# A change to a kernel

A Trainium2 kernel in raw Bass. Each change is traced through the code before it is run; then its result is given, and at the end why.

## The inputs

The reference program's inputs, by name, type and shape:

~~~text
x: float32 [50000, 128]
src: int32 [25000]
dst: int32 [25000]
edge_attr_64: float32 [25000, 64]
L0_gnn_W1_l: float32 [128, 128]
L0_gnn_W1_r: float32 [128, 128]
L0_gnn_b1: float32 [128]
L0_gnn_W2_l: float32 [128, 128]
L0_gnn_W2_r: float32 [128, 128]
L0_gnn_b2: float32 [128]
L1_gnn_W_neigh1: float32 [128, 128]
L1_gnn_b_neigh1: float32 [128]
L1_gnn_W_self1: float32 [128, 128]
L1_gnn_b_self1: float32 [128]
L1_gnn_W_neigh2: float32 [128, 128]
L1_gnn_b_neigh2: float32 [128]
L1_gnn_W_self2: float32 [128, 128]
L1_gnn_b_self2: float32 [128]
L2_gnn_W1_l: float32 [128, 128]
L2_gnn_W1_r: float32 [128, 128]
L2_gnn_b1: float32 [128]
L2_gnn_W2_l: float32 [128, 128]
L2_gnn_W2_r: float32 [128, 128]
L2_gnn_b2: float32 [128]
L3_gnn_W1: float32 [320, 128]
L3_gnn_b1: float32 [128]
L3_gnn_W2: float32 [128, 128]
L3_gnn_b2: float32 [128]
L3_gnn_Wg: float32 [256, 128]
L3_gnn_bg: float32 [128]
L3_gnn_Wt: float32 [256, 128]
L3_gnn_bt: float32 [128]
L3_gnn_gamma: float32 [128]
L3_gnn_beta: float32 [128]
~~~

## The kernel

This version passes the check below. Parts that the changes do not touch are left out, as marked.

~~~python
from contextlib import ExitStack
import concourse.bass as bass
from concourse import mybir
F32 = mybir.dt.float32
BF16 = mybir.dt.bfloat16
I32 = mybir.dt.int32
ALU = mybir.AluOpType
ACT = mybir.ActivationFunctionType
AX_X = mybir.AxisListType.X
P = 128
N, D, E, DE = 50000, 128, 25000, 64
TILES = 3
GN = TILES * P
NG = -(-N // GN)
NP = NG * GN
WIN = GN // 2
HALF = WIN // TILES
NW = 2 * NG
# ... lines 19 to 21 left out
EPAD = EP + 2 * P
CH = 4
NEG = EP // P // CH
# ... lines 25 to 30 stand in the diff
           "L1_gnn_W_neigh1", "L1_gnn_W_self1", "L1_gnn_W_neigh2", "L1_gnn_W_self2",
           "L2_gnn_W1_l", "L2_gnn_W1_r", "L2_gnn_W2_l", "L2_gnn_W2_r",
           "W1_src", "W1_dst", "W1_edge", "L3_gnn_W2", "Wg_self", "Wt_self", "Wg_agg", "Wt_agg"]
BIASES = ["L0_gnn_b1", "L0_gnn_b2", "L1_gnn_b_neigh1", "L1_gnn_b_neigh2", "L2_gnn_b1", "L2_gnn_b2",
          "L3_gnn_b2", "L3_gnn_bg", "L3_gnn_bt",
          "L1_gnn_b_self1", "L1_gnn_b_self2", "L3_gnn_gamma", "L3_gnn_beta"]
NB = 9
class Count:
    def __init__(self, sem, unit=1, start=0):
        self.sem, self.unit, self.base = sem, unit, start
class Group:
    def __init__(self, eng, it, c, kept):
        self.eng, self.it, self.c, self.kept = eng, it, c, kept
# ... lines 44 to 51 left out
    def turn(self):
        return self.c % 2
    @property
    def number(self):
        return self.c if self.it is None else self.it * SLOTS + self.c
    def exists(self, n=NG):
        return self.it is not None or 0 <= self.c < n
    def value(self, unit, const):
        if self.it is None:
            return const
        if (unit, const) not in self.kept:
            self.kept[unit, const] = self.eng.snap(self.it * unit + const)
        return self.kept[unit, const]
    def wait(self, count, ago=0):
        const = count.base + count.unit * (self.c + 1 - ago)
        self.eng.wait_ge(count.sem, self.value(SLOTS * count.unit, const))
    def wait_slot(self, counts, ago=0):
        count = counts[self.slot]
        const = count.base + count.unit * (self.c // SLOTS + 1 - ago)
        self.eng.wait_ge(count.sem, self.value(count.unit, const))
def each_group(eng, n, ahead, step, behind=0):
    from_loop, loops = -(-behind // SLOTS), (n - ahead) // SLOTS
    for c in range(SLOTS * from_loop):
        step(Group(eng, None, c, {}))
    with eng.Fori(from_loop, loops) as it:
        kept = {}
        for c in range(SLOTS):
            step(Group(eng, it, c, kept))
    for c in range(SLOTS * loops, n + behind):
        step(Group(eng, None, c, {}))
def first(eng, c):
    return Group(eng, None, c, {})
def gnn_kernel(nc, x, src_flat, dst_flat, dst_before, dst_after, edge_cols, edge_attr, weights,
               biases, b1_col, out):
    ctx = ExitStack()
    with ctx:
        def sb(name, shape, dt=F32):
            return ctx.enter_context(nc.sbuf_tensor(name, shape, dt))
        def sem(name):
            return ctx.enter_context(nc.semaphore(name))
        def count(name, start=CREDIT):
            return Count(sem(name), 1, start)
        def ring(name, unit, start=0):
            return [Count(sem(f"{name}{s}"), unit, start) for s in range(SLOTS)]
        h1, x1, h2, x2, h3, x3 = [nc.dram_tensor(n, (NP, D), F32, kind="Internal").ap()
                                  for n in ("h1", "x1", "h2", "x2", "h3", "x3")]
        message_rows = nc.dram_tensor("message_rows", (EPAD, D), F32, kind="Internal").ap()
# ... lines 99 to 102 left out
        bias_conv = sb("bias_conv", [P, 6, GN], BF16)
        bias_edge = sb("bias_edge", [P, CH * P], BF16)
        bias_gate = sb("bias_gate", [P, 2, 2 * P], BF16)
        ident = sb("ident", [P, P])
        ones_row = sb("ones_row", [1, P])
# ... lines 108 to 114 stand in the diff
        t_inv = sb("t_inv", [P, WT * P])
        e_idx = sb("e_idx", [P, NEG * 2 * CH], I32)
        own = sb("own", [P, SLOTS, GN])
        res = sb("res", [P, SLOTS, GN])
        msg = sb("msg", [P, SLOTS, 2, P])
        spread = sb("spread", [P, SLOTS, 2, WIN])
        done = sb("done", [P, SLOTS, GN])
        idx = sb("idx", [P, SLOTS, 2 * CH], I32)
        own_t = sb("own_t", [P, 2, GN])
        agg_t = sb("agg_t", [P, 2, GN])
        squares = sb("squares", [P, 2, GN])
        positive = sb("positive", [P, SLOTS, GN])
        gate = sb("gate", [P, 2, GN])
# ... lines 128 to 136 stand in the diff
        root = sb("root", [P, SLOTS, TILES])
# ... lines 138 to 147 stand in the diff
        hd = sb("hd", [P, SLOTS, CH, P])
        hs_t = sb("hs_t", [P, 2, CH * P])
        hd_t = sb("hd_t", [P, 2, CH * P])
# ... lines 151 to 158 left out
        def b(name):
            k = BIASES.index(name)
            return b_sb[:, k * P:(k + 1) * P]
        def tiles(ap):
            return ap.rearrange("p (t f) -> p t f", t=TILES)
# ... lines 164 to 180 left out
        more_cols = sem("more_cols")
        more_at = sem("more_at")
        more_in = sem("more_in")
# ... lines 184 to 189 stand in the diff
        own_in = ring("own_in", 16)
        res_in = ring("res_in", 16)
        msg_in = ring("msg_in", 32)
# ... lines 193 to 195 left out
        own_turned = count("own_turned")
        own_kept = count("own_kept")
        agg_made = count("agg_made")
        agg_kept_a = count("agg_kept_a")
# ... lines 200 to 202 left out
        relu_done = count("relu_done")
        sq_done = count("sq_done")
        root_done = count("root_done")
        cap_done = count("cap_done")
        rinv_done = count("rinv_done")
        sum_res = count("sum_res")
        stats_done = count("stats_done")
        mv_done = count("mv_done")
        std_done = count("std_done")
        rstd_done = count("rstd_done")
        shift_done = count("shift_done")
        done_v = count("done_v")
        done_a = count("done_a")
        hidden_done = count("hidden_done")
        messages_made = count("messages_made")
        gates_done = count("gates_done")
        diff_done = count("diff_done")
        gated_done = count("gated_done")
# ... lines 221 to 232 stand in the diff
            dict(kind="relu", own=x1, res=None, out=h2, wl="L1_gnn_W_neigh1", wr="L1_gnn_W_self1", bias=2),
            dict(kind="ln", own=h2, res=x1, out=x2, wl="L1_gnn_W_neigh2", wr="L1_gnn_W_self2", bias=3),
            dict(kind="relu", own=x2, res=None, out=h3, wl="L2_gnn_W1_l", wr="L2_gnn_W1_r", bias=4),
            dict(kind="ln", own=h3, res=x2, out=x3, wl="L2_gnn_W2_l", wr="L2_gnn_W2_r", bias=5),
            dict(kind="edge"),
            dict(kind="gate", own=x3, res=None, out=out),
        ]
        NODE = [idx_set, own_turned, own_kept, agg_made, spread_set, out_made]
        UNIT = [agg_kept_a, sq_done, root_done, cap_done, rinv_done]
        NORM = [sum_res, stats_done, mv_done]
        STEPS = {
# ... lines 244 to 262 stand in the diff
            for r, start in ((own_in, 0), (res_in, 0), (msg_in, 0), (hs_in, 0), (out_left, 16)):
                for c in r:
                    c.base = start
            for ph, phase in enumerate(PHASES):
                if ph:
                    eng.wait_ge(phase_done, ph)
                program(phase)
                n = NEG if phase["kind"] == "edge" else NG
                for c in STEPS[phase["kind"]]:
                    c.base += n
                rings = [own_in, out_left, hs_in if phase["kind"] == "edge" else msg_in]
# ... lines 274 to 279 stand in the diff
                :, bass.ds(g.number, 1), :].rearrange("p g f -> p (g f)")
        def last_pieces(table, tile):
            at = (NG - 1) * GN
            whole, rest = divmod(N - at, TILES)
            assert rest
            return ((tile[0:whole, :],
                     table[at:at + whole * TILES, :].rearrange("(p t) f -> p (t f)", t=TILES)),
                    (tile[whole:whole + 1, 0:rest * D],
                     table[at + whole * TILES:N, :].rearrange("(p t) f -> p (t f)", t=rest)))
# ... lines 289 to 296 left out
        x_zero = sb("x_zero", [P, (EPAD - EP) // P * D])
# ... lines 298 to 304 left out
        class Extra:
# ... lines 306 to 329 left out
            def wait(self, *counted):
                eng = self.eng
                item = eng.snap(self.item, min_val=1, max_val=1 << 20)
                values = [eng.snap(item * unit) for _, unit in counted]
                for (one, _), value in zip(counted, values):
                    eng.wait_ge(one, value)
                eng.sem_inc(self.passed, 1)
# ... lines 337 to 386 left out
        def _(sp):
            for tile, source in LOADS:
                sp.dma_start(tile, source).then_inc(loaded, 16)
# ... lines 390 to 398 left out
            for c in out_left:
                sp.sem_inc(c.sem, 16)
            tails = [0]
            def load_pieces(pieces, into):
                (to, source), (to_rest, source_rest) = pieces
                sp.dma_start(to, source).then_inc(tail_in, 16)
# ... lines 405 to 407 left out
            def load(g, table, tile, into):
                if table is x and g.it is None and g.c == NG - 1:
                    load_pieces(last_pieces(x, tile), into)
                else:
                    sp.dma_start(tile, of_group(table, g)).then_inc(into.sem, 16)
            def stores_landed(n):
                for s, c in enumerate(out_left):
# ... lines 415 to 425 stand in the diff
                        load(g, phase["res"], res[:, g.slot, :], res_in[g.slot])
                def step(g):
                    if (g + LEAD).exists():
                        loads(g + LEAD)
                    if (g - late).exists():
                        store(g - late)
                def store(g):
                    g.wait(result)
                    if phase["out"] is out and g.it is None and g.c == NG - 1:
# ... lines 435 to 438 left out
                    else:
                        sp.dma_start(of_group(phase["out"], g), done[:, g.slot, :]) \
                            .then_inc(out_left[g.slot].sem, 16)
                for c in range(LEAD):
                    loads(first(sp, c))
                each_group(sp, NG, LEAD + 1, step, behind=late)
                stores_landed(NG)
            def edge_phase():
                def loads(g):
                    g.wait(own_turned, ago=SLOTS)
                    into = own_in[g.slot]
                    if g.it is None and g.c == NEG - 1:
# ... lines 451 to 458 left out
                def step(g):
                    if (g + LEAD).exists(NEG):
                        loads(g + LEAD)
                    g.wait(done_v)
                    sp.dma_start(of_chunks(message_rows, g), e_out[:, g.slot, :, :]) \
                        .then_inc(out_left[g.slot].sem, 16)
                for c in range(LEAD):
                    loads(first(sp, c))
                each_group(sp, NEG, LEAD + 1, step)
                stores_landed(NEG)
            walk(sp, lambda phase: edge_phase() if phase["kind"] == "edge" else node_phase(phase))
        @block.gpsimd
        def _(pool):
            for c in POOL_COUNTS:
                pool.sem_inc(c.sem, CREDIT)
            pool.iota(pos_i[:, :], pattern=[[1, ROW]], base=0, channel_multiplier=ROW)
            pool.iota(thr_i[:, :], pattern=[[WIN * P, WT]], base=0, channel_multiplier=WIN)
            pool.iota(node_i[:, :], pattern=[[1, TILES], [TILES, HALF]], base=0, channel_multiplier=0)
            pool.iota(edge_i[:, :], pattern=[[1, P]], base=0, channel_multiplier=0)
            pool.iota(base_i[:, :], pattern=[[WIN, NW]], base=0, channel_multiplier=0)
            pool.iota(part_i[:, :], pattern=[[1, 1]], base=0, channel_multiplier=1).then_inc(shaped, 1)
            pool.memset(ident[:, :], 0.0).then_inc(shaped, 1)
            pool.memset(ones_row[:, :], 1.0)
# ... lines 482 to 488 stand in the diff
            pool.wait_ge(shaped, 3)
            pool.affine_select(out=ident[:, :], in_=ident[:, :], compare_op=ALU.not_equal, fill=1.0,
                               base=0, pattern=[[-1, P]], channel_multiplier=1).then_inc(shaped, 1)
            def fetch(into, table, at, bound, counted):
                pool.indirect_dma_start(into, None, table, bass.IndirectOffsetOnAxis(ap=at, axis=0),
                                        bounds_check=bound, oob_is_err=False) \
                    .then_inc(counted, 16)
# ... lines 496 to 506 left out
            def node_phase(phase, extra_rounds):
                table = message_rows if phase["kind"] == "gate" else phase["own"]
                bound = (E if phase["kind"] == "gate" else N) - 1
                def gather(g):
                    g.wait(idx_set)
                    g.wait(agg_made, ago=SLOTS)
                    pool.sem_inc(gathers_begun, 1)
# ... lines 514 to 518 left out
                def fetch_round(r, window):
# ... lines 520 to 524 left out
                    if phase["kind"] == "gate":
                        pool.dma_start(x_msg[:, :], message_rows[bass.ds(at, P), :]).then_inc(more_at, 16)
                        extra.wait((more_at, 48))
                        pool.dma_start(x_src[:, :], src_flat[bass.ds(at, P), :]).then_inc(more_in, 16)
                    else:
# ... lines 530 to 553 stand in the diff
                    g.wait(own_turned, ago=SLOTS)
                    pool.sem_inc(gathers_begun, 1)
# ... lines 556 to 560 left out
                each_group(pool, NEG, 0, gathers)
            walk(pool, lambda phase: edge_phase() if phase["kind"] == "edge" else
                 extra.choose(lambda extra_rounds: node_phase(phase, extra_rounds)))
        @block.scalar
        def _(act):
# ... lines 566 to 571 stand in the diff
                def stage(g):
                    act.activation(idx[:, g.slot, 0:2], table[:, bass.ds(g.number * 2, 2)], ACT.Copy) \
                        .then_inc(idx_set.sem, 1)
                def keep(g):
                    g.wait(own_turned)
                    g.wait(out_made, ago=2)
                    act.activation(own_t[:, g.turn, :], bank[g.turn][:, 0:GN], ACT.Copy).then_inc(own_kept.sem, 1)
                    if kind != "relu":
                        g.wait(agg_made)
                        act.activation(agg_t[:, g.turn, :], bank[2 + g.turn][:, 0:GN], ACT.Copy) \
                            .then_inc(agg_kept_a.sem, 1)
                def relu(g):
                    g.wait(out_made)
                    g.wait_slot(out_left, ago=1)
                    act.activation(done[:, g.slot, :], bank[4 + g.turn][:, 0:GN], ACT.Relu) \
                        .then_inc(relu_done.sem, 1)
                def norms(g):
                    made = bank[4 + g.turn][:, 0:GN]
                    g.wait(out_made)
                    g.wait(done_v if kind == "unit" else sum_res, ago=SLOTS)
                    act.activation(positive[:, g.slot, :], made, ACT.Relu)
                    for t in range(TILES):
                        squared = act.activation(squares[:, g.turn, t * P:(t + 1) * P], made[:, t * P:(t + 1) * P], ACT.Square,
                                                 accum_out=sumsq[:, g.slot, t:t + 1])
                    squared.then_inc(sq_done.sem, 1)
                    g.wait(sq_done)
                    act.activation(root[:, g.slot, :], sumsq[:, g.slot, :], ACT.Sqrt).then_inc(root_done.sem, 1)
                def deviation(g):
                    g.wait(mv_done)
                    act.activation(root_ln[:, g.slot, :], mv[:, g.slot, :, 1], ACT.Sqrt, bias=eps_ln[:, :]) \
                        .then_inc(std_done.sem, 1)
                def gates(g):
                    g.wait(out_made)
                    g.wait(upd_done, ago=2)
                    made = pair[2 + g.turn][:, 0:TILES * 2 * P].rearrange("p (t k f) -> p t k f", t=TILES, k=2)
# ... lines 607 to 621 stand in the diff
                        g.wait(agg_made)
                        stage(g + SLOTS)
# ... lines 624 to 637 stand in the diff
                        .then_inc(idx_set.sem, 1)
                def keep(g):
                    g.wait(own_turned)
                    g.wait(out_made, ago=2)
                    act.activation(hs_t[:, g.turn, :], bank[g.turn], ACT.Copy).then_inc(own_kept.sem, 1)
                def step(g):
                    if (g + 1).exists(NEG):
                        keep(g + 1)
                    if (g + SLOTS).exists(NEG):
                        g.wait(own_turned)
                        stage(g + SLOTS)
                    g.wait(out_made)
                    g.wait(messages_made, ago=2)
                    act.activation(hidden_t[:, g.turn, :], bank[6], ACT.Silu, bias=b1_sb[:, :]) \
                        .then_inc(hidden_done.sem, 1)
                for c in range(SLOTS):
                    stage(first(act, c))
                keep(first(act, 0))
                each_group(act, NEG, SLOTS, step)
            walk(act, lambda phase: edge_phase() if phase["kind"] == "edge" else node_phase(phase))
        @block.tensor
        def _(pe):
            for c in PE_COUNTS:
                pe.sem_inc(c.sem, CREDIT)
# ... lines 662 to 672 left out
            for k in range(4):
                for t in range(WT):
                    source = by_win[:, k, t, :] if k < 3 else win_inv[:, t, :]
# ... lines 676 to 682 left out
            pe.sem_inc(more_used, 1)
            extra = Extra(pe, more_passed_pe)
            def node_phase(phase, extra_rounds):
                kind = phase["kind"]
                def front(g):
                    g.wait_slot(own_in)
                    g.wait(own_kept, ago=2)
# ... lines 690 to 692 left out
                    turned.then_inc(own_turned.sem, 1)
                    g.wait_slot(msg_in)
                    g.wait(spread_set)
                    g.wait(agg_kept_v if kind == "relu" else agg_kept_a, ago=2)
# ... lines 697 to 708 left out
                def convolve(g):
                    g.wait(own_kept)
                    g.wait(agg_kept_v if kind == "relu" else agg_kept_a)
                    g.wait({"relu": relu_done, "unit": sq_done, "unit_ln": sq_done, "ln": sum_res}[kind], ago=2)
# ... lines 713 to 720 left out
                def gates(g):
                    g.wait(own_kept)
                    g.wait(agg_kept_a)
                    g.wait(gates_done, ago=2)
# ... lines 725 to 735 left out
                def step(g):
# ... lines 737 to 741 left out
            def edge_phase():
                def front(g):
                    g.wait_slot(own_in)
                    g.wait_slot(hs_in)
                    g.wait(own_kept, ago=2)
                    g.wait(agg_kept_v, ago=2)
# ... lines 748 to 752 left out
                    turned.then_inc(own_turned.sem, 1)
                def hidden(g):
                    g.wait(own_kept)
                    g.wait(agg_kept_v)
                    g.wait(hidden_done, ago=1)
# ... lines 758 to 761 left out
                def messages(g):
                    g.wait(hidden_done)
                    g.wait(done_v, ago=1)
# ... lines 765 to 770 left out
                def step(g):
# ... lines 772 to 780 left out
        def _(v):
            for c in DVE_COUNTS:
                v.sem_inc(c.sem, CREDIT)
# ... lines 784 to 805 left out
            v.sem_inc(cols_ready, 1)
# ... lines 807 to 848 left out
            for t in range(WT):
                then(v.tensor_scalar(junk[:, :], got_f[:, t, :], thr[:, t:t + 1], None, ALU.is_lt, ALU.add,
                                     accum_out=cnt[:, t:t + 1]))
            then(v.scalar_tensor_tensor(start_f[:, :], row_f[:, :], float(ROW), cnt[:, :], ALU.mult, ALU.add))
            v.tensor_copy(start_i[:, :], start_f[:, :]).then_inc(wins_wanted, 1)
            v.sem_inc(more_cols, 1)
# ... lines 855 to 870 left out
            then(v.tensor_scalar(more_f[:, :], more_i[:, :], -1.0, 0.0, ALU.add, ALU.max))
# ... lines 872 to 879 left out
            def spread_round(r, window):
                extra.wait((more_at, 48))
                v.tensor_tensor(x_local[:, :], x_dst[:, :], win_base[:, bass.ds(window, 1)], ALU.subtract) \
                    .then_inc(more_dst, 1)
                extra.wait((more_dst, 1))
                v.tensor_scalar(x_spread[:, :], node_of_col[:, :], x_local[:, :], x_inv[:, :], ALU.is_equal,
                                ALU.mult).then_inc(more_spread, 1)
# ... lines 887 to 889 left out
            def inc(ins, counted):
                ins.then_inc(counted.sem, 1)
            def node_phase(phase, extra_rounds):
                kind = phase["kind"]
                def build(g, k):
                    if k == 0:
                        g.wait(agg_made, ago=SLOTS)
                    at = bass.ds(g.number * 2 + k, 1)
                    return v.tensor_scalar(spread[:, g.slot, k, :], node_of_col[:, :], t_dst[:, at],
                                           t_inv[:, at], ALU.is_equal, ALU.mult)
                def build_both(g):
                    build(g, 0)
                    inc(build(g, 1), spread_set)
                def keep(g):
                    if kind == "relu":
# ... lines 905 to 915 stand in the diff
                    else:
                        g.wait_slot(res_in)
                    for t in range(TILES):
                        tile = slice(t * P, (t + 1) * P)
                        if kind == "unit":
                            last = v.tensor_scalar(done[:, g.slot, tile], positive[:, g.slot, tile],
                                                   rinv[:, t:t + 1], None, ALU.mult)
                        else:
                            last = v.scalar_tensor_tensor(y_all[:, g.slot, tile], positive[:, g.slot, tile],
# ... lines 925 to 932 stand in the diff
                    g.wait(written)
# ... lines 934 to 948 stand in the diff
                        tile = slice(t * P, (t + 1) * P)
# ... lines 950 to 969 stand in the diff
                        last = v.scalar_tensor_tensor(u[:, tile], u[:, tile], mv_in[:, g.slot, t, 0:1],
                                                      b("L3_gnn_gamma"), ALU.subtract, ALU.mult)
# ... lines 972 to 992 stand in the diff
                        if ahead:
                            build(g + LEAD, 0)
                    def build_second():
                        if ahead:
                            inc(build(g + LEAD, 1), spread_set)
                    if extra_rounds and (g + 1).exists():
                        more(g + 1)
                    if kind == "relu":
                        build_first()
# ... lines 1002 to 1057 stand in the diff
                    g.wait(out_made, ago=2)
                    v.tensor_copy(hd_t[:, g.turn, :], bank[2 + g.turn])
                    inc(v.tensor_copy(ea_t[:, g.turn, :], bank[4 + g.turn][0:DE, :]), agg_kept_v)
                def step(g):
                    if (g + 1).exists(NEG):
                        keep(g + 1)
                    g.wait(messages_made)
                    g.wait_slot(out_left, ago=1)
                    inc(v.tensor_copy(e_out[:, g.slot, :, :].rearrange("p c f -> p (c f)"), bank[7]), done_v)
                keep(first(v, 0))
                each_group(v, NEG, 1, step)
            walk(v, lambda phase: edge_phase() if phase["kind"] == "edge" else
                 extra.choose(lambda extra_rounds: node_phase(phase, extra_rounds)))
def kernel(**inputs):
# ... lines 1072 to 1078 left out
    before = _np.concatenate([_np.full(1, -1, dst.dtype), dst[:EP - 1]])
# ... lines 1080 to 1082 left out
    made = {"W1_src": w1[:D], "W1_dst": w1[D:2 * D],
            "W1_edge": _np.concatenate([w1[2 * D:], _np.zeros((P - DE, D), w1.dtype)]),
            "Wg_self": wg[:D], "Wt_self": wt[:D], "Wg_agg": wg[D:], "Wt_agg": wt[D:]}
# ... lines 1086 to 1105 left out
~~~

## The check

Each version is built for the chip and then run in the instruction-level simulator with its race detector on. The run must end, and the outputs must be finite and agree with the reference within bounds. A version can fail by a data race, a semaphore race, a deadlock, NaN or inf, wrong values, a read of memory that it has not written, or a refusal by the build. The simulator fills memory that was never written with NaN and refuses most reads of bytes that still belong to an earlier tile.

## Change 1, to the kernel above

~~~diff
--- before.py
+++ after.py
@@ -25,6 +25,7 @@
 OUTSIDE = 1 << 20
 SLOTS = 4
 LEAD = 3
+GATE_LAGS = (0, 1, 2, 3, 4)
 LN_EPS, NORM_EPS = 1e-5, 1e-12
 CREDIT = 4
 WEIGHTS = ["L0_gnn_W1_l", "L0_gnn_W1_r", "L0_gnn_W2_l", "L0_gnn_W2_r",
@@ -108,7 +109,7 @@
         ones_b = sb("ones_b", [P, P], BF16)
         node_of_col = sb("node_of_col", [P, WIN])
         eps_ln = sb("eps_ln", [P, 1])
-        minus_half = sb("minus_half", [P, TILES])
+        minus_half = sb("minus_half", [P, 2, TILES])
         t_src = sb("t_src", [P, WT * P])
         t_pos = sb("t_pos", [P, WT * P])
         t_dst = sb("t_dst", [P, WT * P])
@@ -128,9 +129,11 @@
         trans = sb("trans", [P, 2, GN])
         y_all = sb("y", [P, SLOTS, GN])
         u_all = sb("u", [P, SLOTS, GN])
-        hb_all = sb("hb", [P, SLOTS, GN])
+        hb = sb("hb", [P, SLOTS, GN])
         stats_in = sb("stats_in", [P, SLOTS, TILES, 6])
         stats = sb("stats", [P, SLOTS, TILES, 6])
+        sums = sb("sums", [P, SLOTS, TILES])
+        less_mean = sb("less_mean", [P, SLOTS, TILES])
         mv_in = sb("mv_in", [P, SLOTS, TILES, 2])
         mv = sb("mv", [P, SLOTS, TILES, 2])
         sumsq = sb("sumsq", [P, SLOTS, TILES])
@@ -138,10 +141,9 @@
         root_ln = sb("root_ln", [P, SLOTS, TILES])
         capped = sb("capped", [P, TILES])
         rinv = sb("rinv", [P, TILES])
-        rstd_in = sb("rstd_in", [P, SLOTS, TILES])
         rstd = sb("rstd", [P, SLOTS, TILES])
-        vpe_in = sb("vpe_in", [P, SLOTS, TILES])
-        vpe = sb("vpe", [P, SLOTS, TILES])
+        variances = sb("variances", [P, SLOTS, 2, TILES])
+        powers = sb("powers", [P, SLOTS, 2, TILES])
         shift = sb("shift", [P, SLOTS, TILES])
         e_attr = sb("e_attr", [P, SLOTS, CH, DE])
         hs = sb("hs", [P, SLOTS, CH, P])
@@ -184,6 +186,7 @@
         more_dst = sem("more_dst")
         more_spread = sem("more_spread")
         more_passed_pool, more_passed_pe, more_passed_v = [sem(f"more_passed_{e}") for e in ("pool", "pe", "v")]
+        table_in = sem("table_in")
         gathers_begun = sem("gathers_begun")
         more_used = sem("more_used")
         phase_done = sem("phase_done")
@@ -221,12 +224,11 @@
         upd_done = count("upd_done")
         inner_stats = count("inner_stats")
         inner_mean = count("inner_mean")
-        inner_mv = count("inner_mv")
-        outer_mean = count("outer_mean")
-        inner_pow = count("inner_pow")
         beta_done = count("beta_done")
         gamma_done = count("gamma_done")
-        outer_pow = count("outer_pow")
+        mean_done = count("mean_done")
+        variances_set = count("variances_set")
+        powers_done = count("powers_done")
         PHASES = [
             dict(kind="unit", own=x, res=None, out=h1, wl="L0_gnn_W1_l", wr="L0_gnn_W1_r", bias=0),
             dict(kind="unit_ln", own=h1, res=x, out=x1, wl="L0_gnn_W2_l", wr="L0_gnn_W2_r", bias=1),
@@ -244,19 +246,17 @@
             "unit": NODE + UNIT + [done_v],
             "unit_ln": NODE + UNIT + [std_done, rstd_done, done_v] + NORM,
             "relu": NODE + [agg_kept_v, relu_done],
-            "ln": NODE + [agg_kept_a, std_done, rstd_done, done_v] + NORM,
+            "ln": NODE + [agg_kept_a, std_done, rstd_done, shift_done, done_a] + NORM,
             "edge": [idx_set, own_turned, own_kept, agg_kept_v, out_made, hidden_done, messages_made, done_v],
-            "gate": NODE + [agg_kept_a, gates_done, diff_done, gated_done, upd_done, inner_stats,
-                            inner_mean, inner_mv, inner_pow, beta_done, gamma_done, outer_mean,
-                            outer_pow, shift_done, done_a] + NORM,
+            "gate": [],
         }
         ACT_COUNTS = [idx_set, own_kept, agg_kept_a, sq_done, root_done, std_done, relu_done, hidden_done,
                       gates_done, done_a]
         DVE_COUNTS = [spread_set, agg_kept_v, cap_done, rinv_done, sum_res, shift_done,
                       stats_done, mv_done, rstd_done, done_v, diff_done, gated_done, upd_done,
-                      inner_stats, inner_mean, inner_mv, outer_mean, beta_done, gamma_done]
+                      inner_stats, inner_mean, mean_done, variances_set, gamma_done]
         PE_COUNTS = [own_turned, agg_made, out_made, messages_made]
-        POOL_COUNTS = [inner_pow, outer_pow]
+        POOL_COUNTS = [beta_done, powers_done]
         def walk(eng, program):
             for c in ACT_COUNTS + DVE_COUNTS + PE_COUNTS + POOL_COUNTS:
                 c.base = CREDIT
@@ -274,6 +274,9 @@
                 for r in rings + ([res_in] if phase.get("res") is not None else []):
                     for s, c in enumerate(r):
                         c.base += c.unit * len(range(s, n, SLOTS))
+        def both_norms(g):
+            inner, outer = ((g - lag).exists() for lag in GATE_LAGS[1::2])
+            return slice(0 if inner else 1, 2 if outer else 1) if inner or outer else None
         def of_group(table, g):
             rows = table.shape[0] // GN * GN
             return table[0:rows, :].rearrange("(g p t) f -> p g (t f)", p=P, t=TILES)[
@@ -415,11 +418,12 @@
                     sp.wait_ge(c.sem, c.base + c.unit * len(range(s, n, SLOTS)))
                 sp.sem_inc(phase_done, 1)
             def node_phase(phase):
-                last_read = {"gate": beta_done}.get(phase["kind"], own_turned)
-                result, late = {"relu": (relu_done, 0), "unit": (done_v, 1), "unit_ln": (done_v, 2),
-                                "ln": (done_v, 1), "gate": (done_a, 2)}[phase["kind"]]
+                last_reads = [diff_done, beta_done] if phase["kind"] == "gate" else [own_turned]
+                result, late = {"relu": (relu_done, 0), "unit": (done_v, 1), "unit_ln": (done_v, 3),
+                                "ln": (done_a, 2), "gate": (done_a, 4)}[phase["kind"]]
                 def loads(g):
-                    g.wait(last_read, ago=SLOTS)
+                    for last_read in last_reads:
+                        g.wait(last_read, ago=SLOTS)
                     load(g, phase["own"], own[:, g.slot, :], own_in[g.slot])
                     if phase["res"] is not None:
                         g.wait(sum_res, ago=SLOTS)
@@ -482,7 +486,7 @@
             pool.memset(ones_b[:, :], 1.0)
             pool.memset(x_zero[:, :], 0.0)
             pool.memset(eps_ln[:, :], LN_EPS)
-            pool.memset(minus_half[:, :], -0.5)
+            pool.memset(minus_half[:, :, :], -0.5)
             pool.memset(msg[:, :, :, :], 0.0)
             pool.memset(hs[:, :, :, :], 0.0)
             pool.memset(hd[:, :, :, :], 0.0).then_inc(shaped, 1)
@@ -530,24 +534,36 @@
                         pool.dma_start(x_src[:, :], src_flat[bass.ds(at, P), :]).then_inc(more_at, 16)
                         extra.wait((more_at, 48))
                         fetch(x_msg[:, :], table, x_src[:, :], N - 1, more_in)
-                def power(g, variance, to, source, counted):
-                    g.wait(variance)
-                    pool.tensor_tensor(to[:, g.slot, :], source[:, g.slot, :], minus_half[:, :], ALU.pow) \
-                        .then_inc(counted.sem, 1)
+                def add_beta(g):
+                    g.wait_slot(own_in)
+                    g.wait(sum_res, ago=SLOTS)
+                    beta = b("L3_gnn_beta").rearrange("p (o f) -> p o f", o=1).to_broadcast([P, TILES, P])
+                    pool.tensor_tensor(tiles(hb[:, g.slot, :]), tiles(own[:, g.slot, :]), beta, ALU.add) \
+                        .then_inc(beta_done.sem, 1)
+                def raise_variances(g):
+                    which = both_norms(g)
+                    if which is None:
+                        pool.sem_inc(powers_done.sem, 1)
+                        return
+                    g.wait(variances_set)
+                    pool.tensor_tensor(powers[:, g.slot, which, :], variances[:, g.slot, which, :],
+                                       minus_half[:, which, :], ALU.pow).then_inc(powers_done.sem, 1)
                 def step(g):
                     if (g + LEAD).exists():
                         gather(g + LEAD)
                     if extra_rounds and (g + 1).exists():
                         more(g + 1)
-                    if phase["kind"] == "gate" and g.exists():
-                        power(g, inner_mv, rstd_in, vpe_in, inner_pow)
-                    if phase["kind"] == "gate" and (g - 1).exists():
-                        power(g - 1, mv_done, rstd, vpe, outer_pow)
+                    if phase["kind"] == "gate":
+                        if (g + 1).exists():
+                            add_beta(g + 1)
+                        raise_variances(g)
+                if phase["kind"] == "gate":
+                    add_beta(first(pool, 0))
                 for c in range(LEAD):
                     gather(first(pool, c))
                 if extra_rounds:
                     more(first(pool, 0))
-                each_group(pool, NG, LEAD, step, behind=1 if phase["kind"] == "gate" else 0)
+                each_group(pool, NG, LEAD, step, behind=GATE_LAGS[-1] if phase["kind"] == "gate" else 0)
             def edge_phase():
                 def gathers(g):
                     g.wait(idx_set)
@@ -566,6 +582,8 @@
             for c in ACT_COUNTS:
                 act.sem_inc(c.sem, CREDIT)
             act.wait_ge(tables_ready, 1)
+            act.activation(root[:, 0, :], eps_ln[:, :].to_broadcast([P, TILES]), ACT.Sqrt).then_inc(table_in, 1)
+            act.wait_ge(table_in, 1)
             def node_phase(phase):
                 kind = phase["kind"]
                 table = t_pos if kind == "gate" else t_src
@@ -607,15 +625,26 @@
                     act.activation(tiles(gate[:, g.turn, :]), made[:, :, 0, :], ACT.Sigmoid)
                     act.activation(tiles(trans[:, g.turn, :]), made[:, :, 1, :], ACT.Tanh) \
                         .then_inc(gates_done.sem, 1)
+                def sum_squares(g):
+                    g.wait(mean_done)
+                    for t in range(TILES):
+                        tile = slice(t * P, (t + 1) * P)
+                        squared = act.activation(squares[:, g.turn, tile], y_all[:, g.slot, tile], ACT.Square,
+                                                 bias=less_mean[:, g.slot, t:t + 1],
+                                                 accum_out=sumsq[:, g.slot, t:t + 1])
+                    squared.then_inc(sq_done.sem, 1)
                 def normalise(g):
                     g.wait(shift_done)
                     g.wait_slot(out_left, ago=1)
+                    scale = powers[:, (g + 3).slot, 1, :] if kind == "gate" else rstd[:, g.slot, :]
                     for t in range(TILES):
                         tile = slice(t * P, (t + 1) * P)
                         last = act.activation(done[:, g.slot, tile], y_all[:, g.slot, tile], ACT.Identity,
-                                              scale=rstd[:, g.slot, t:t + 1], bias=shift[:, g.slot, t:t + 1])
+                                              scale=scale[:, t:t + 1], bias=shift[:, g.slot, t:t + 1])
                     last.then_inc(done_a.sem, 1)
                 def step(g):
+                    if kind == "gate" and (g - 3).exists():
+                        sum_squares(g - 3)
                     if (g + 1).exists():
                         keep(g + 1)
                     if (g + SLOTS).exists():
@@ -624,14 +653,15 @@
                     late = {"ln": 1, "unit_ln": 2}.get(kind)
                     if late and (g - late).exists():
                         deviation(g - late)
-                    if g.exists():
-                        {"relu": relu, "unit": norms, "unit_ln": norms, "gate": gates}.get(kind, lambda g: None)(g)
-                    if kind == "gate" and (g - 2).exists():
-                        normalise(g - 2)
+                    if g.exists() and kind != "ln":
+                        {"relu": relu, "unit": norms, "unit_ln": norms, "gate": gates}[kind](g)
+                    result = {"ln": 2, "gate": 4}.get(kind)
+                    if result and (g - result).exists():
+                        normalise(g - result)
                 for c in range(SLOTS):
                     stage(first(act, c))
                 keep(first(act, 0))
-                each_group(act, NG, SLOTS, step, behind={"ln": 1, "unit_ln": 2, "gate": 2}.get(kind, 0))
+                each_group(act, NG, SLOTS, step, behind={"ln": 2, "unit_ln": 3, "gate": 4}.get(kind, 0))
             def edge_phase():
                 def stage(g):
                     act.activation(idx[:, g.slot, :], e_idx[:, bass.ds(g.number * 2 * CH, 2 * CH)], ACT.Copy) \
@@ -905,11 +935,12 @@
                         g.wait(agg_made)
                         g.wait(out_made, ago=2)
                         inc(v.tensor_copy(agg_t[:, g.turn, :], bank[2 + g.turn][:, 0:GN]), agg_kept_v)
-                def unit_rows(g):
-                    g.wait(root_done)
+                def cap_norms(g):
                     inc(v.tensor_scalar(capped[:, :], root[:, g.slot, :], NORM_EPS, None, ALU.max), cap_done)
+                def invert_norms(g):
                     g.wait(cap_done)
                     inc(v.reciprocal(rinv[:, :], capped[:, :]), rinv_done)
+                def unit_rows(g):
                     g.wait(rinv_done)
                     if kind == "unit":
                         g.wait_slot(out_left, ago=1)
@@ -925,8 +956,9 @@
                                                           rinv[:, t:t + 1], res[:, g.slot, tile], ALU.mult, ALU.add)
                     inc(last, done_v if kind == "unit" else sum_res)
                 def add_residual(g):
+                    g.wait_slot(res_in)
+                    g.wait(done_a, ago=SLOTS)
                     g.wait(out_made)
-                    g.wait_slot(res_in)
                     inc(v.tensor_tensor(y_all[:, g.slot, :], bank[4 + g.turn][:, 0:GN], res[:, g.slot, :], ALU.add),
                         sum_res)
                 def take_stats(g, rows, to, written, counted):
@@ -934,15 +966,14 @@
                     for t in range(TILES):
                         taken = v.bn_stats(to[:, g.slot, t, :], rows[:, g.slot, t * P:(t + 1) * P])
                     inc(taken, counted)
-                def take_moments(g, to, source, taken, between, counted):
-                    g.wait(taken)
-                    between()
+                def take_moments(g, to, source, counted):
                     for t in range(TILES):
                         last = v.bn_aggr(to[:, g.slot, t, :], source[:, g.slot, t, :])
                     inc(last, counted)
-                def normalise(g):
+                def invert_deviation(g):
                     g.wait(std_done)
                     inc(v.reciprocal(rstd[:, g.slot, :], root_ln[:, g.slot, :]), rstd_done)
+                def normalise(g):
                     g.wait(rstd_done)
                     g.wait_slot(out_left, ago=1)
                     for t in range(TILES):
@@ -950,20 +981,101 @@
                         last = v.tensor_scalar(done[:, g.slot, tile], y_all[:, g.slot, tile], mv[:, g.slot, t, 0:1],
                                                rstd[:, g.slot, t:t + 1], ALU.subtract, ALU.mult)
                     inc(last, done_v)
-                def update(g):
+                def shift_rows(g):
+                    g.wait(rstd_done)
+                    inc(v.scalar_tensor_tensor(shift[:, g.slot, :], mv[:, g.slot, :, 0], -1.0, rstd[:, g.slot, :],
+                                               ALU.mult, ALU.mult), shift_done)
+                def unit_step(g, build_first, build_second):
+                    if (g - 1).exists():
+                        (g - 1).wait(root_done)
+                        cap_norms(g - 1)
+                    build_first()
+                    if (g - 1).exists():
+                        invert_norms(g - 1)
+                    build_second()
+                    if (g - 1).exists():
+                        unit_rows(g - 1)
+                def unit_ln_step(g, build_first, build_second):
+                    if (g - 2).exists():
+                        (g - 2).wait(stats_done)
+                    if (g - 1).exists():
+                        (g - 1).wait(root_done)
+                        cap_norms(g - 1)
+                    if (g - 2).exists():
+                        take_moments(g - 2, mv, stats, mv_done)
+                    build_first()
+                    if (g - 3).exists():
+                        invert_deviation(g - 3)
+                    if (g - 1).exists():
+                        invert_norms(g - 1)
+                    build_second()
+                    if (g - 1).exists():
+                        unit_rows(g - 1)
+                    if (g - 3).exists():
+                        normalise(g - 3)
+                    if (g - 1).exists():
+                        take_stats(g - 1, y_all, stats, sum_res, stats_done)
+                def ln_step(g, build_first, build_second):
+                    if (g - 1).exists():
+                        (g - 1).wait(stats_done)
+                    if g.exists():
+                        add_residual(g)
+                    if (g - 1).exists():
+                        take_moments(g - 1, mv, stats, mv_done)
+                    if (g - 2).exists():
+                        invert_deviation(g - 2)
+                    build_first()
+                    if (g - 2).exists():
+                        shift_rows(g - 2)
+                    build_second()
+                    if g.exists():
+                        take_stats(g, y_all, stats, sum_res, stats_done)
+                def gate_step(g, build_first, build_second):
                     h, gt, tr, u = own[:, g.slot, :], gate[:, g.turn, :], trans[:, g.turn, :], u_all[:, g.slot, :]
-                    g.wait(gates_done)
-                    inc(v.tensor_tensor(u, h, tr, ALU.subtract), diff_done)
-                    g.wait(diff_done)
-                    inc(v.tensor_tensor(u, u, gt, ALU.mult), gated_done)
-                    g.wait(gated_done)
-                    inc(v.tensor_tensor(u, u, tr, ALU.add), upd_done)
-                def add_beta(g):
-                    beta = b("L3_gnn_beta").rearrange("p (o f) -> p o f", o=1).to_broadcast([P, TILES, P])
-                    inc(v.tensor_tensor(tiles(hb_all[:, g.slot, :]), tiles(own[:, g.slot, :]), beta, ALU.add), beta_done)
-                def inner_norm(g):
-                    g.wait(inner_mean)
-                    inc(v.tensor_scalar(vpe_in[:, g.slot, :], mv_in[:, g.slot, :, 1], LN_EPS, None, ALU.add), inner_mv)
+                    if (g - 1).exists():
+                        (g - 1).wait(inner_stats)
+                    if g.exists():
+                        g.wait(gates_done)
+                        inc(v.tensor_tensor(u, h, tr, ALU.subtract), diff_done)
+                    if (g - 4).exists():
+                        outer_shift(g - 4)
+                    if (g - 1).exists():
+                        take_moments(g - 1, mv_in, stats_in, inner_mean)
+                    if g.exists():
+                        g.wait(diff_done)
+                        inc(v.tensor_tensor(u, u, gt, ALU.mult), gated_done)
+                    build_first()
+                    if g.exists():
+                        g.wait(gated_done)
+                        inc(v.tensor_tensor(u, u, tr, ALU.add), upd_done)
+                    set_variances(g)
+                    if (g - 1).exists():
+                        scale_by_gamma(g - 1)
+                    if g.exists():
+                        take_stats(g, u_all, stats_in, upd_done, inner_stats)
+                    if (g - 2).exists():
+                        add_own(g - 2)
+                    build_second()
+                    if (g - 2).exists():
+                        (g - 2).wait(sum_res)
+                        inc(v.tensor_scalar(less_mean[:, (g - 2).slot, :], sums[:, (g - 2).slot, :], -1.0 / D, None,
+                                            ALU.mult), mean_done)
+                def set_variances(g):
+                    inner, outer = g - 1, g - 3
+                    last = None
+                    if inner.exists():
+                        inner.wait(inner_mean)
+                        last = v.tensor_scalar(variances[:, g.slot, 0, :], mv_in[:, inner.slot, :, 1], LN_EPS, None,
+                                               ALU.add)
+                    if outer.exists():
+                        outer.wait(sq_done)
+                        last = v.tensor_scalar(variances[:, g.slot, 1, :], sumsq[:, outer.slot, :], 1.0 / D, LN_EPS,
+                                               ALU.mult, ALU.add)
+                    if last is None:
+                        v.sem_inc(variances_set.sem, 1)
+                    else:
+                        inc(last, variances_set)
+                def scale_by_gamma(g):
                     u = u_all[:, g.slot, :]
                     for t in range(TILES):
                         tile = slice(t * P, (t + 1) * P)
@@ -972,21 +1084,19 @@
                     inc(last, gamma_done)
                 def add_own(g):
                     g.wait(gamma_done)
-                    g.wait(inner_pow)
+                    g.wait(beta_done)
+                    (g + 1).wait(powers_done)
                     g.wait(done_a, ago=SLOTS)
                     for t in range(TILES):
                         tile = slice(t * P, (t + 1) * P)
                         last = v.scalar_tensor_tensor(y_all[:, g.slot, tile], u_all[:, g.slot, tile],
-                                                      rstd_in[:, g.slot, t:t + 1], hb_all[:, g.slot, tile],
-                                                      ALU.mult, ALU.add)
+                                                      powers[:, (g + 1).slot, 0, t:t + 1], hb[:, g.slot, tile],
+                                                      ALU.mult, ALU.add, accum_out=sums[:, g.slot, t:t + 1])
                     inc(last, sum_res)
-                def outer_variance(g):
-                    g.wait(outer_mean)
-                    inc(v.tensor_scalar(vpe[:, g.slot, :], mv[:, g.slot, :, 1], LN_EPS, None, ALU.add), mv_done)
                 def outer_shift(g):
-                    g.wait(outer_pow)
-                    inc(v.scalar_tensor_tensor(shift[:, g.slot, :], mv[:, g.slot, :, 0], -1.0, rstd[:, g.slot, :],
-                                               ALU.mult, ALU.mult), shift_done)
+                    (g + 3).wait(powers_done)
+                    inc(v.tensor_tensor(shift[:, g.slot, :], less_mean[:, g.slot, :], powers[:, (g + 3).slot, 1, :],
+                                        ALU.mult), shift_done)
                 def step(g):
                     ahead = (g + LEAD).exists()
                     def build_first():
@@ -1002,56 +1112,15 @@
                         build_second()
                         if (g + 1).exists():
                             keep(g + 1)
-                    if kind == "unit":
-                        build_first()
-                        build_second()
-                        if (g - 1).exists():
-                            unit_rows(g - 1)
-                    if kind == "unit_ln":
-                        build_first()
-                        if (g - 1).exists():
-                            unit_rows(g - 1)
-                        if (g - 2).exists():
-                            normalise(g - 2)
-                        if (g - 1).exists():
-                            take_stats(g - 1, y_all, stats, sum_res, stats_done)
-                            take_moments(g - 1, mv, stats, stats_done, build_second, mv_done)
-                        else:
-                            build_second()
-                    if kind == "ln":
-                        if g.exists():
-                            add_residual(g)
-                        build_first()
-                        if (g - 1).exists():
-                            normalise(g - 1)
-                        if g.exists():
-                            take_stats(g, y_all, stats, sum_res, stats_done)
-                            take_moments(g, mv, stats, stats_done, build_second, mv_done)
-                    if kind == "gate":
-                        if g.exists():
-                            update(g)
-                            add_beta(g)
-                        if (g - 2).exists():
-                            outer_shift(g - 2)
-                        if g.exists():
-                            take_stats(g, u_all, stats_in, upd_done, inner_stats)
-                            take_moments(g, mv_in, stats_in, inner_stats, build_first, inner_mean)
-                        if (g - 1).exists():
-                            add_own(g - 1)
-                        if g.exists():
-                            inner_norm(g)
-                        if (g - 1).exists():
-                            take_stats(g - 1, y_all, stats, sum_res, stats_done)
-                            take_moments(g - 1, mv, stats, stats_done, build_second, outer_mean)
-                            outer_variance(g - 1)
-                        else:
-                            build_second()
+                    else:
+                        {"unit": unit_step, "unit_ln": unit_ln_step, "ln": ln_step,
+                         "gate": gate_step}[kind](g, build_first, build_second)
                 for c in range(LEAD):
                     build_both(first(v, c))
                 if extra_rounds:
                     more(first(v, 0))
                 keep(first(v, 0))
-                each_group(v, NG, LEAD, step, behind={"unit": 1, "unit_ln": 2, "ln": 1, "gate": 2}.get(kind, 0))
+                each_group(v, NG, LEAD, step, behind={"unit": 1, "unit_ln": 3, "ln": 2, "gate": 4}.get(kind, 0))
             def edge_phase():
                 def keep(g):
                     g.wait(own_turned)
~~~

### Trace

1. The diff, hunk by hunk.
- `GATE_LAGS = (0, 1, 2, 3, 4)` is new.
- `minus_half` becomes [P, 2, TILES]. `hb_all` becomes `hb`. `sums`, `less_mean`, `variances` and `powers` are new, and `rstd_in`, `vpe_in` and `vpe` go.
- New semaphore `table_in`. New counts `mean_done`, `variances_set` and `powers_done`.
- `STEPS["ln"]` swaps `done_v` for `shift_done, done_a`. `STEPS["gate"]` becomes empty. `beta_done` moves to POOL.
- `both_norms(g)` picks which half of `variances` exists.
- SP: new `last_reads`, new store lags, and "ln" stores wait on `done_a`.
- POOL: `add_beta` writes `hb`, `raise_variances` writes `powers`.
- ACT: a first `Sqrt` of `eps_ln` into `root[:, 0, :]`, `sum_squares`, and `normalise` for "ln".
- DVE: the steps are split and re-lagged, and `add_own` accumulates into `sums`.

2. `STEPS["gate"] = []`. The gate phase is last in `PHASES`, and bases advance only after `program(phase)`. Nothing uses them afterwards.

3. Count bases. "ln" now increments `shift_done` (`shift_rows`) and `done_a` (ACT `normalise`) NG times each and `done_v` not at all, which matches the new list. `sq_done` sits in `UNIT`, so its base in the gate phase is 4 + 2·NG, equal to its value. `variances_set` and `powers_done` step once per trip on DVE and POOL, both with `behind` 4, so both run trips 0 to 134 (NG = ⌈50000/384⌉ = 131).

4. The added ACT instruction at start. It reads `eps_ln`, which POOL writes by `pool.memset(eps_ln[:, :], LN_EPS)` before `shaped` reaches 3. ACT waits only on `tables_ready`. The lines that raise `tables_ready` are left out. The write to `root[:, 0, :]` is ordered before later writes by `act.wait_ge(table_in, 1)`.

5. Bare increments. Do `v.sem_inc(variances_set.sem, 1)` and `pool.sem_inc(powers_done.sem, 1)` overtake an engine increment on the same semaphore? The Trainium skill, "PSUM — Partial Sum Buffer", states that a sequencer instruction can fire while earlier engine instructions are in flight. `both_norms` uses lags `GATE_LAGS[1::2]` = (1, 3).
- Trip 0: neither group −1 nor −3 exists, so the bare increment is the first one. The value goes from 4 to 5.
- Trips 1 to 133 are real. Trip 133 has outer group 130.
- Trip 134: groups 133 and 131 do not exist, so the increment is bare.
- DVE trip 134 begins with `outer_shift(130)`, whose `(g + 3).wait(powers_done)` needs base + 134. It comes before `set_variances(134)`.

6. Following trip 134 on POOL. In trip 133, `raise_variances` waits on `variances_set` and issues `pool.tensor_tensor(powers[:, 1, which, :], ...)` (slot 133 % 4 = 1) with `.then_inc(powers_done.sem, 1)`. Trip 134 has no `gather`, no `add_beta` and no `more`, since groups 137 and 135 do not exist. Its only instruction is `pool.sem_inc(powers_done.sem, 1)`, reached by `which is None` with no wait before it.
- After trip 132 the value is base + 133, counting trips 0 to 132.
- The pow of trip 133 adds one at completion.
- The bare increment of trip 134 adds one at issue on the sequencer.
- DVE's wait in `outer_shift(130)` is `Group(133).wait(powers_done)`, that is base + 133 + 1 = base + 134.
Either of the two increments takes the value from base + 133 to base + 134. Nothing orders the bare one after the pow's completion. The wait can pass on the bare increment while `powers[:, 1, 1, :]` is unwritten, and `outer_shift` reads exactly those bytes. This is a wait that two different increments can meet.

7. The same pattern on DVE. The bare `variances_set` increment of trip 134 follows the `powers_done` wait of `outer_shift(130)`. When the pow meets that wait, POOL has already passed its last wait on `variances_set` (base + 134), so the increment comes after it. It is unordered only through the fault of step 6. At trip 0 on POOL, the bare increment precedes pow(1) in issue, and the first DVE wait, `add_own(0)` with `(g + 1).wait(powers_done)`, needs base + 2, so both increments.

8. Slot reuse of `variances` and `powers`. `set_variances(g)` overwrites slot g, last read by pow(g−4). `outer_shift(g−4)` in the same trip waited for pow(g−1), so that closes. Pow(g) overwrites `powers` slot g. DVE read it in trip g−3, and `variances_set(g)` is a later DVE completion. ACT `normalise(g−7)` reads `powers[:, (g−4).slot, 1, :]`. DVE's `add_own(g−3)` in trip g−1 waits `done_a` with `ago=SLOTS`, which is group g−7, before `set_variances(g)`. The chain holds.

9. `sumsq`, `less_mean`, `sums`. `sum_squares(j)` waits `mean_done(j)`, raised in DVE trip j+2, after `set_variances` read `sumsq` of group j−4 in trip j−1. `less_mean(j)` is rewritten after `add_own(j)` waited `done_a(j−4)`, which follows `sum_squares(j−4)`. The read of `sums` is guarded by `(g - 2).wait(sum_res)`. In `squares`, turn j % 2 is rewritten by ACT two trips later, with the `mean_done` wait behind `done_a` only for j−4, and the `sq_done(j−2)` wait comes in `set_variances` of trip j+1, before `mean_done(j)` in trip j+2. That closes it.

10. `hb` and `own`. `add_beta(g)` waits `own_in` and `sum_res` of g−4, the last reader of `hb`. SP reloads `own` after both `diff_done` and `beta_done`, and PE's turn of `own` precedes `gates_done` and so `diff_done`.

11. Cycles in the gate phase. DVE trip g needs `gates_done(g)`, and ACT trip g first needs `mean_done(g−3)` from DVE trip g−1. ACT `normalise(g−4)` waits `shift_done` from early in DVE trip g, after `gates(g)`. SP step s loads s+3 after `diff_done(s−1)`, then stores s−4. `add_own(g−2)` needs `done_a(g−6)`. Every wait points backwards.

12. "unit_ln" and "ln". In DVE trip g, `invert_deviation(g−3)` needs `std_done(g−3)` from ACT trip g−1, and ACT `deviation(g−2)` needs `mv_done(g−2)` from early in DVE trip g. In "ln", `y_all` reuse is guarded by the new `g.wait(done_a, ago=SLOTS)`. The loop bound with `behind=4` gives `from_loop` = 1, so in-loop groups g−4 ≥ 0.

13. Arithmetic. `Square` with bias −mean gives Σ(y−mean)², then /D + eps, pow −0.5, and `shift` = −mean · rstd. This is a layer norm. `Square` is listed among the cheap functions with a 1 ULP budget. How the builder accumulates `accum_out` on `scalar_tensor_tensor` the Trainium skill does not say.

14. Weighing. No cycle and no unguarded slot reuse appear in the printed lines. The fault found is the unguarded `pool.sem_inc(powers_done.sem, 1)` at trip 134, directly behind pow(133), against DVE's wait for base + 134. It is present on every schedule as an ambiguity, and the stale read of `powers` is only its consequence. The order of `eps_ln` against the first `Sqrt` and the `accum_out` build remain undecided by the printed lines. The forecast is a semaphore race at the end of the gate phase.

Verdict before the run: it fails with a semaphore race (chance of passing: 27 in 100).

### Result

The version failed with a semaphore race.

~~~text
SemaphoreRace: DVE (I-27592) waits for semaphore $182 powers_done >= 138, which can be met by Pool (I-9757) (incremented it to 138) and also by Pool (I-9758) (incremented it to 139): on hardware the wait may pass after either.
~~~

## Trying a fix

Step 6 names it: `powers_done` >= 138 is base 4 plus 134, Pool (I-9757) is the pow of trip 133, and I-9758 is the bare increment of trip 134. No wait needs that increment, nor its twin on `variances_set`; both are dropped, while trip 0 keeps its pair.

~~~diff
--- before.py
+++ after.py
@@ -544,5 +544,6 @@
                     which = both_norms(g)
                     if which is None:
-                        pool.sem_inc(powers_done.sem, 1)
+                        if g.exists():
+                            pool.sem_inc(powers_done.sem, 1)
                         return
                     g.wait(variances_set)
@@ -1072,8 +1073,8 @@
                         last = v.tensor_scalar(variances[:, g.slot, 1, :], sumsq[:, outer.slot, :], 1.0 / D, LN_EPS,
                                                ALU.mult, ALU.add)
-                    if last is None:
+                    if last is not None:
+                        inc(last, variances_set)
+                    elif g.exists():
                         v.sem_inc(variances_set.sem, 1)
-                    else:
-                        inc(last, variances_set)
                 def scale_by_gamma(g):
                     u = u_all[:, g.slot, :]
~~~

After the patch the pow of trip 133 is the last increment of `powers_done`, so only it can meet 138. Trip 0 still raises both counts, which keeps every later target intact. The gate phase is last, so the lower final values shift no base. The run had already reached the end of that phase. What remains is a hidden fault in the last stores or in values compared only at the end, such as the `accum_out` sums. Chance of passing: 83 in 100.

The patched version passed the check.

The run confirms that the check passes without the trip 134 increments; the patched version was not run on a chip. The patch cures the fault and gives up nothing. The `variances_set` hunk, for an increment already ordered after POOL's last wait, was not tested alone. "The run had already reached the end of that phase" goes too far: 139 shows POOL at trip 134, not the last stores done.

## Why change 1 failed

Before the change, `inner_pow` and `outer_pow` were separate counts, and after the opening credit only a pow instruction raised them. A chip would be at risk too: `outer_shift(130)` could read `powers[:, 1, 1, :]` before the pow writes it (not run).

The trace in hindsight. The forecast was right, and step 6 decided it. One sentence of step 7 is false: the bare `variances_set` increment of trip 134 is not unordered through the fault of step 6, because POOL's pow of trip 133 and its bare increment both come after POOL's last `g.wait(variances_set)`, so whichever of them meets DVE's wait, POOL's last wait on `variances_set` has already passed. Step 4 left the order of `eps_ln` against the first `Sqrt` to left-out lines, and step 13 left `accum_out` on `scalar_tensor_tensor` undecided. The patched version keeps both lines, so the checker accepts them, which settles nothing about the chip. The trace named no second independent fault.

To carry over. When a change pads a counter with a bare `sem_inc` on trips that have no work, check each such trip: if an earlier engine instruction that increments the same semaphore can still be in flight, a wait that counts its increment but not the bare one can pass on the bare one, unless the bare increment is ordered after that wait.
